# Rescheduling of per-tile gather, transpose, pairwise-product and weight-split work against the dense-layer group order in a DLRM forward kernel

A Trainium2 kernel in raw Bass, reviewed for correctness before it was run.

## The reference

~~~python
import numpy as np
import jax
import jax.numpy as jnp
def _softmax(x, axis=-1):
    return jax.nn.softmax(x, axis=axis)
def _gelu(x):
    return jax.nn.gelu(x, approximate=True)
def _silu(x):
    return jax.nn.silu(x)
def _sigmoid(x):
    return jax.nn.sigmoid(x)
def _layernorm(x, axis=-1, eps=1e-05):
    m = jnp.mean(x, axis=axis, keepdims=True)
    v = jnp.var(x, axis=axis, keepdims=True)
    return (x - m) / jnp.sqrt(v + eps)
def _scatter_add(tgt, idx, src, axis=0):
    return tgt.at[idx].add(src)
def _segment_sum(src, seg, n):
    return jax.ops.segment_sum(src, seg, n)
kernel_name = 'mk_rec_standalone_d1_rec_r8_170cd6'
def setup_inputs(seed: int=0):
    np.random.seed(seed)
    _w = jnp.asarray
    def _rec_inputs():
        import jax
        import jax.numpy as jnp
        _rk = jax.random.key(seed)
        r_numerical = 8.7408e-05 + 1.0001 * jax.random.normal(jax.random.fold_in(_rk, 1), (512, 13), jnp.float32)
        r_cat_features = jnp.stack([jax.random.randint(jax.random.fold_in(jax.random.fold_in(_rk, 2), 0), (512,), 2, 12500, jnp.int32), jax.random.randint(jax.random.fold_in(jax.random.fold_in(_rk, 2), 1), (512,), 1, 99999, jnp.int32), jax.random.randint(jax.random.fold_in(jax.random.fold_in(_rk, 2), 2), (512,), 0, 12500, jnp.int32), jax.random.randint(jax.random.fold_in(jax.random.fold_in(_rk, 2), 3), (512,), 0, 12500, jnp.int32), jax.random.randint(jax.random.fold_in(jax.random.fold_in(_rk, 2), 4), (512,), 10, 99997, jnp.int32), jax.random.randint(jax.random.fold_in(jax.random.fold_in(_rk, 2), 5), (512,), 0, 99993, jnp.int32), jax.random.randint(jax.random.fold_in(jax.random.fold_in(_rk, 2), 6), (512,), 2, 99999, jnp.int32), jax.random.randint(jax.random.fold_in(jax.random.fold_in(_rk, 2), 7), (512,), 1, 99995, jnp.int32), jax.random.randint(jax.random.fold_in(jax.random.fold_in(_rk, 2), 8), (512,), 0, 12500, jnp.int32), jax.random.randint(jax.random.fold_in(jax.random.fold_in(_rk, 2), 9), (512,), 2, 99999, jnp.int32), jax.random.randint(jax.random.fold_in(jax.random.fold_in(_rk, 2), 10), (512,), 0, 99999, jnp.int32), jax.random.randint(jax.random.fold_in(jax.random.fold_in(_rk, 2), 11), (512,), 6, 99999, jnp.int32), jax.random.randint(jax.random.fold_in(jax.random.fold_in(_rk, 2), 12), (512,), 0, 99999, jnp.int32), jax.random.randint(jax.random.fold_in(jax.random.fold_in(_rk, 2), 13), (512,), 3, 99996, jnp.int32), jax.random.randint(jax.random.fold_in(jax.random.fold_in(_rk, 2), 14), (512,), 0, 99999, jnp.int32), jax.random.randint(jax.random.fold_in(jax.random.fold_in(_rk, 2), 15), (512,), 3, 99997, jnp.int32), jax.random.randint(jax.random.fold_in(jax.random.fold_in(_rk, 2), 16), (512,), 0, 99999, jnp.int32), jax.random.randint(jax.random.fold_in(jax.random.fold_in(_rk, 2), 17), (512,), 0, 99998, jnp.int32), jax.random.randint(jax.random.fold_in(jax.random.fold_in(_rk, 2), 18), (512,), 10, 99997, jnp.int32), jax.random.randint(jax.random.fold_in(jax.random.fold_in(_rk, 2), 19), (512,), 0, 99999, jnp.int32), jax.random.randint(jax.random.fold_in(jax.random.fold_in(_rk, 2), 20), (512,), 0, 12500, jnp.int32), jax.random.randint(jax.random.fold_in(jax.random.fold_in(_rk, 2), 21), (512,), 1, 12500, jnp.int32), jax.random.randint(jax.random.fold_in(jax.random.fold_in(_rk, 2), 22), (512,), 1, 99997, jnp.int32), jax.random.randint(jax.random.fold_in(jax.random.fold_in(_rk, 2), 23), (512,), 2, 12500, jnp.int32), jax.random.randint(jax.random.fold_in(jax.random.fold_in(_rk, 2), 24), (512,), 1, 12500, jnp.int32), jax.random.randint(jax.random.fold_in(jax.random.fold_in(_rk, 2), 25), (512,), 2, 99995, jnp.int32)], axis=1)
        return (r_numerical, r_cat_features)
    r_numerical, r_cat_features = _rec_inputs()
    def _L0_rec_setup():
        import jax, jax.numpy as jnp
        import numpy as np
        B = 4096
        NUM_DENSE = 13
        PAD_DENSE = 16
        T = 26
        V = 12500
        E = 128
        BOTTOM_DIMS = [512, 256, 128]
        TOP_DIMS = [1024, 1024, 512, 256, 1]
        N_FEAT = T + 1
        PAIR = N_FEAT * (N_FEAT - 1) // 2
        TOP_IN = PAIR + E
        TOP_PAD = 480
        def _glorot(key, fan_in, fan_out):
            s = np.sqrt(2.0 / (fan_in + fan_out))
            return jax.random.normal(key, (fan_in, fan_out), jnp.float32) * s
        key = jax.random.key(seed)
        ks = jax.random.split(key, 32)
        inp = {'numerical': jax.random.normal(ks[0], (B, NUM_DENSE), jnp.float32), 'cat_features': jax.random.randint(ks[1], (B, T), 0, V, jnp.int32), 'emb_tables': jax.random.normal(ks[2], (T, V, E), jnp.float32) * 0.01}
        d_in = PAD_DENSE
        for i, d in enumerate(BOTTOM_DIMS):
            inp[f'bw{i}'] = _glorot(ks[3 + 2 * i], d_in, d)
            inp[f'bb{i}'] = jax.random.normal(ks[4 + 2 * i], (d,), jnp.float32) * np.sqrt(1.0 / d)
            d_in = d
        d_in = TOP_PAD
        for i, d in enumerate(TOP_DIMS):
            inp[f'tw{i}'] = _glorot(ks[12 + 2 * i], d_in, d)
            inp[f'tb{i}'] = jax.random.normal(ks[13 + 2 * i], (d,), jnp.float32) * np.sqrt(1.0 / d)
            d_in = d
        return inp
    _L0_rec_all = _L0_rec_setup()
    _L0_rec_in = {k: v for k, v in _L0_rec_all.items() if k in ('emb_tables', 'bw0', 'bb0', 'bw1', 'bb1', 'bw2', 'bb2', 'tw0', 'tb0', 'tw1', 'tb1', 'tw2', 'tb2', 'tw3', 'tb3', 'tw4', 'tb4')}
    del _L0_rec_all
    return {'r_numerical': r_numerical, 'r_cat_features': r_cat_features, 'L0_rec_emb_tables': _L0_rec_in['emb_tables'], 'L0_rec_bw0': _L0_rec_in['bw0'], 'L0_rec_bb0': _L0_rec_in['bb0'], 'L0_rec_bw1': _L0_rec_in['bw1'], 'L0_rec_bb1': _L0_rec_in['bb1'], 'L0_rec_bw2': _L0_rec_in['bw2'], 'L0_rec_bb2': _L0_rec_in['bb2'], 'L0_rec_tw0': _L0_rec_in['tw0'], 'L0_rec_tb0': _L0_rec_in['tb0'], 'L0_rec_tw1': _L0_rec_in['tw1'], 'L0_rec_tb1': _L0_rec_in['tb1'], 'L0_rec_tw2': _L0_rec_in['tw2'], 'L0_rec_tb2': _L0_rec_in['tb2'], 'L0_rec_tw3': _L0_rec_in['tw3'], 'L0_rec_tb3': _L0_rec_in['tb3'], 'L0_rec_tw4': _L0_rec_in['tw4'], 'L0_rec_tb4': _L0_rec_in['tb4']}
def reference(r_numerical, r_cat_features, L0_rec_emb_tables, L0_rec_bw0, L0_rec_bb0, L0_rec_bw1, L0_rec_bb1, L0_rec_bw2, L0_rec_bb2, L0_rec_tw0, L0_rec_tb0, L0_rec_tw1, L0_rec_tb1, L0_rec_tw2, L0_rec_tb2, L0_rec_tw3, L0_rec_tb3, L0_rec_tw4, L0_rec_tb4):
    import jax
    import jax.numpy as jnp
    def _L0_rec_ref(numerical, cat_features, emb_tables, bw0, bb0, bw1, bb1, bw2, bb2, tw0, tb0, tw1, tb1, tw2, tb2, tw3, tb3, tw4, tb4):
        import jax, jax.numpy as jnp
        import numpy as np
        B = 4096
        NUM_DENSE = 13
        PAD_DENSE = 16
        T = 26
        V = 12500
        E = 128
        BOTTOM_DIMS = [512, 256, 128]
        TOP_DIMS = [1024, 1024, 512, 256, 1]
        N_FEAT = T + 1
        PAIR = N_FEAT * (N_FEAT - 1) // 2
        TOP_IN = PAIR + E
        TOP_PAD = 480
        def _glorot(key, fan_in, fan_out):
            s = np.sqrt(2.0 / (fan_in + fan_out))
            return jax.random.normal(key, (fan_in, fan_out), jnp.float32) * s
        b = numerical.shape[0]
        x = jnp.pad(numerical, ((0, 0), (0, PAD_DENSE - NUM_DENSE)))
        for w, bias in ((bw0, bb0), (bw1, bb1), (bw2, bb2)):
            x = jax.nn.relu(x @ w + bias)
        bottom_out = x
        emb_out = jax.vmap(lambda tab, idx: tab[idx], in_axes=(0, 1), out_axes=1)(emb_tables, cat_features)
        feats = jnp.concatenate([bottom_out[:, None, :], emb_out], axis=1)
        Z = jnp.einsum('bnd,bmd->bnm', feats, feats)
        iu, ju = jnp.triu_indices(N_FEAT, k=1)
        pair = Z[:, iu, ju]
        x = jnp.concatenate([bottom_out, pair, jnp.zeros((b, TOP_PAD - TOP_IN), feats.dtype)], axis=1)
        tops = ((tw0, tb0), (tw1, tb1), (tw2, tb2), (tw3, tb3), (tw4, tb4))
        for i, (w, bias) in enumerate(tops):
            x = x @ w + bias
            if i < len(tops) - 1:
                x = jax.nn.relu(x)
        return x
    y = _L0_rec_ref(r_numerical, r_cat_features, L0_rec_emb_tables, L0_rec_bw0, L0_rec_bb0, L0_rec_bw1, L0_rec_bb1, L0_rec_bw2, L0_rec_bb2, L0_rec_tw0, L0_rec_tb0, L0_rec_tw1, L0_rec_tb1, L0_rec_tw2, L0_rec_tb2, L0_rec_tw3, L0_rec_tb3, L0_rec_tw4, L0_rec_tb4)
    return y
_drawn_inputs = setup_inputs
def setup_inputs(seed=0):
    import zlib
    import numpy as np
    out = dict(_drawn_inputs(seed))
    spreads = {}
    factors = {}
    for name, (base, spread) in spreads.items():
        noise = np.random.default_rng([zlib.crc32(name.encode()), seed]).standard_normal(out[name].shape)
        drawn = base * np.exp(spread * noise) if base else spread * noise
        out[name] = jnp.asarray(drawn.astype(out[name].dtype))
    for name, factor in factors.items():
        out[name] = (out[name] * factor).astype(out[name].dtype)
    return out
~~~

## The kernel before

This version deadlocked:

~~~text
DeadlockException: Deadlock detected!
simulate(): machine quiescent with 45 timeline(s) still parked — deadlock:
  core 0 I-1829: parked on SemWait { wait: SyncWait { sync_type: semaphore, id: 162, ant_name: Some("group_done"), wait_mode: sem_ge_imm, wait_value: Some(12), wait_reg: None }, receive_overhead_ns: 8 }
  core 0 I-1831: parked on DeviceAcquire { device: Engine { engine: Activation, component: WAIT_STAGE }, role: OTHER, parts: DeviceParts { mask: 65535, mode: 0 } }
  core 0 I-1833: parked on DeviceAcquire { device: Engine { engine: Activation, component: WAIT_STAGE }, role: OTHER, parts: DeviceParts { mask: 65535, mode: 0 } }
  core 0 I-1835: parked on DeviceAcquire { device: Engine { engine: Activation, component: WAIT_STAGE }, role: OTHER, parts: DeviceParts { mask: 65535, mode: 0 } }
  core 0 I-1837: parked on DeviceAcquire { device: Engine { engine: Activation, component: WAIT_STAGE }, role: OTHER, parts: DeviceParts { mask: 65535, mode: 0 } }
  core 0 I-1838: parked on DeviceAcquire { device: Engine { engine: Activation, component: WAIT_STAGE }, role: OTHER, parts: DeviceParts { mask: 65535, mode: 0 } }
  core 0 I-1839: parked on DeviceAcquire { device: Engine { engine: Activation, component: WAIT_STAGE }, role: OTHER, parts: DeviceParts { mask: 65535, mode: 0 } }
  core 0 I-1840: parked on DeviceAcquire { device: Engine { engine: Activation, component: WAIT_STAGE }, role: OTHER, parts: DeviceParts { mask: 65535, mode: 0 } }
[cut]
~~~

~~~python
from contextlib import ExitStack
import concourse.bass as bass
import numpy as np
from concourse import mybir
F32 = mybir.dt.float32
F32R = mybir.dt.float32r
I32 = mybir.dt.int32
U32 = mybir.dt.uint32
ALU = mybir.AluOpType
ACT = mybir.ActivationFunctionType
P = 128
B = 512
E = 128
T = 26
V = 12500
NF = T + 1
NUM_DENSE, PAD_DENSE = 13, 16
TILE = 128
TILES = B // TILE
HALF = 256
HALVES = B // HALF
TOP_PAD = 480
QUAD = 32
WIN = NF // 2
SLOTS = WIN + 1
KT = 4
BOTTOM = [(1, 4), (4, 2), (2, 1), (2, KT)]
TOP = [(KT, 8), (8, 8), (8, 4), (4, 2)]
LAYERS = BOTTOM + TOP + [(2, 1)]
TOP0, TOP1, TOP2, TOP3, LAST = range(len(BOTTOM), len(LAYERS))
BIAS_COLS = [sum(mt for _, mt in LAYERS[:n]) for n in range(len(LAYERS))]
BANK_TABLES = 4
BANKS = -(-T // BANK_TABLES)
GROUP = P // QUAD
DOT_ROWS = (GROUP - 1) * QUAD + NF
CHUNK = 8
CHUNKS = TILE // (GROUP * CHUNK)
W_RING = 4
W_AHEAD = W_RING - 1
ROW_RING = 36
PIECE = 1024
LOADS = [(0, m, 2) for m in range(0, 8, 2)] + [(1, m, 1) for m in range(8)] + [(2, m, 1) for m in range(4)] + [(3, 0, 2)]
def bank_tables(bank):
    return range(bank * BANK_TABLES, min(T, (bank + 1) * BANK_TABLES))
def order():
    groups, pieces, work = [], [], []
    def group(layer, m, at, n, split):
        piece = None
        if split:
            piece = len(pieces)
            pieces.append(dict(layer=layer, m=m, group=len(groups)))
        groups.append(dict(layer=layer, m=m, at=at, n=n, piece=piece,
                           split_result=layer == TOP1 or (split and layer < TOP3)))
        return ("group", len(groups) - 1)
    def layer(n, at, cols, split=False):
        return [group(n, m, at, cols, split) for m in range(LAYERS[n][1])]
    main = [x for n in range(len(BOTTOM)) for x in layer(n, 0, B)]
    for tile in range(2):
        main += layer(TOP0, tile * TILE, TILE) + layer(TOP1, tile * TILE, TILE)
    main += layer(TOP2, 0, HALF, True) + layer(TOP3, 0, HALF, True) + layer(LAST, 0, HALF)
    for n in (TOP0, TOP1, TOP2, TOP3):
        main += layer(n, HALF, HALF, True)
    main += layer(LAST, HALF, HALF)
    side = []
    for b, (first, banks, chunks, pairs) in enumerate(TILE_PLACES):
        side.append((first, ("first", b)))
        side += [(at, ("bank", b * BANKS + j)) for j, at in enumerate(banks)]
        side += [(at, ("chunk", b * CHUNKS + c)) for c, at in enumerate(chunks)]
        side += [(at, ("pairs", b)) for at in pairs]
    side += [(at, ("piece", n)) for n, at in enumerate(PIECE_PLACES)]
    side.sort(key=lambda x: x[0])
    for at, x in enumerate(main):
        work += [y for place, y in side if place == at] + [x]
    return groups, pieces, work
TILE_PLACES = [
    (14, [5, 5, 7, 9, 10, 10, 14], [14, 14, 14, 14], []),
    (14, [14, 14, 19, 23, 25, 26, 27], [28, 29, 29, 29], []),
    (30, [30, 30, 33, 36, 39, 40, 41], [42, 43, 44, 45], [46]),
    (46, [46, 46, 47, 47, 48, 49, 50], [51, 51, 51, 51], [52]),
]
PIECE_PLACES = [31, 34, 37]
def dlrm(nc, cat, dense, emb, bottom_w, top_w, last_w, biases, last_bias, identity, b_mask, out):
    groups, pieces, work = order()
    n_bottom = sum(mt for _, mt in BOTTOM)
    def split_results(i):
        return sum(g["split_result"] for g in groups[:i])
    def writer(g, k, i):
        source = 1 if g["layer"] == 3 else g["layer"] - 1
        return max(n for n in range(i) if groups[n]["layer"] == source and groups[n]["m"] == k)
    ctx = ExitStack()
    with ctx:
        def sb(name, shape, dt=F32):
            return ctx.enter_context(nc.sbuf_tensor(name, shape, dt))
        def sem(name):
            return ctx.enter_context(nc.semaphore(name))
        cat_i = sb("cat_i", [P, TILES * T], I32)
        wrap = sb("wrap", [P, TILES * T])
        row_f = sb("row_f", [P, TILES * T])
        table_base = sb("table_base", [P, TILES * T], I32)
        row_index = sb("row_index", [P, TILES * T], U32)
        rows = sb("rows", [P, ROW_RING, E])
        ident = sb("ident", [P, P])
        mask = sb("mask", [P, WIN, CHUNK], U32)
        bias = sb("bias", [P, BIAS_COLS[LAST]])
        bias_last = sb("bias_last", [1, 1])
        feats = sb("feats", [P, QUAD, GROUP, QUAD])
        bottom_full = sb("bottom_full", [P, B])
        x_dense = bottom_full[0:PAD_DENSE, :]
        pairs = sb("pairs", [P, KT, B])
        pairs_hi = sb("pairs_hi", [P, KT, HALF], F32R)
        pairs_lo = sb("pairs_lo", [P, KT, HALF], F32R)
        plain = sb("plain", [P, 8 * TILE])
        logits = plain[0:1, 0:B]
        split_of = {n: [sb(f"top{n - TOP0}_{part}", [P, LAYERS[n][1] * HALF], F32R) for part in ("hi", "lo")]
                    for n in (TOP0, TOP1, TOP2)}
        full = sb("full", [P, 2, HALF])
        last_x = sb("last_x", [P, 2, HALF])
        raw = [sb(f"raw{n}", [P, mt * kt * P]) for n, (kt, mt) in enumerate(TOP)]
        raw_last = sb("raw_last", [P, 2])
        w_hi = sb("w_hi", [P, W_RING, PIECE], F32R)
        w_lo = sb("w_lo", [P, W_RING, PIECE], F32R)
        bottom_at = [sum(kt * mt * P for kt, mt in BOTTOM[:n]) for n in range(len(BOTTOM) + 1)]
        raw_bottom = raw[2]
        turned = ctx.enter_context(nc.psum_tensor("turned", [P, 2, BANK_TABLES, TILE], F32))
        dots = ctx.enter_context(nc.psum_tensor("dots", [P, 2, CHUNK, P], F32))
        acc = ctx.enter_context(nc.psum_tensor("acc", [P, 2, B], F32))
        cat_loaded, dense_loaded, bias_loaded = sem("cat_loaded"), sem("dense_loaded"), sem("bias_loaded")
        ident_loaded, mask_loaded = sem("ident_loaded"), sem("mask_loaded")
        bottom_loaded = [sem(f"bottom{n}_loaded") for n in range(len(BOTTOM))]
        top_loaded = [sem(f"top{n}_{m}_loaded") for n, m, _ in LOADS]
        last_loaded, bias_last_loaded = sem("last_loaded"), sem("bias_last_loaded")
        gathered = [sem(f"gathered{u}") for u in range(TILES * BANKS)]
        stored = sem("stored")
        base_ready = sem("base_ready")
        index_step = sem("index_step")
        zeroed = sem("zeroed")
        w_hi_ready, w_lo_ready = sem("w_hi_ready"), sem("w_lo_ready")
        group_done = sem("group_done")
        taken = sem("taken")
        lo_ready = sem("lo_ready")
        bank_turned = sem("bank_turned")
        even_moved, odd_moved = sem("even_moved"), sem("odd_moved")
        first_moved = sem("first_moved")
        chunk_done = sem("chunk_done")
        a_moved = sem("a_moved")
        b_moved = sem("b_moved")
        pairs_hi_ready, pairs_lo_ready = sem("pairs_hi_ready"), sem("pairs_lo_ready")
        def result(i):
            g = groups[i]
            layer, m, at, n = g["layer"], g["m"], g["at"], g["n"]
            if g["split_result"]:
                return full[:, split_results(i) % 2, 0:n]
            if layer == 2:
                return bottom_full[:, :]
            if layer in (0, 3):
                return pairs[:, m, :]
            if layer in (1, TOP0):
                return plain[:, m * n:(m + 1) * n]
            assert layer == TOP3
            return last_x[:, m, :]
        def split_result(g):
            hi, lo = split_of[g["layer"]]
            c = g["m"] * HALF + g["at"] % HALF
            return hi[:, c:c + g["n"]], lo[:, c:c + g["n"]]
        def plain_x(g, k):
            layer, at, n = g["layer"], g["at"], g["n"]
            if layer == 0:
                return x_dense
            if layer in (1, TOP0):
                return pairs[:, k, at:at + n]
            if layer == LAST:
                return last_x[:, k, :]
            return plain[:, k * n:(k + 1) * n]
        def split_x(g, k):
            if g["layer"] == TOP0:
                return pairs_hi[:, k, :], pairs_lo[:, k, :]
            hi, lo = split_of[g["layer"] - 1]
            return hi[:, k * HALF:(k + 1) * HALF], lo[:, k * HALF:(k + 1) * HALF]
        def weights(layer, m):
            kt = LAYERS[layer][0]
            if layer < len(BOTTOM):
                at = bottom_at[layer] + m * kt * P
                return raw_bottom[0:PAD_DENSE if layer == 0 else P, at:at + kt * P]
            if layer == LAST:
                return raw_last[:, :]
            return raw[layer - TOP0][:, m * kt * P:(m + 1) * kt * P]
        def weights_loaded(eng, layer, m):
            if layer < len(BOTTOM):
                eng.wait_ge(bottom_loaded[layer], 16)
            elif layer == LAST:
                eng.wait_ge(last_loaded, 16)
            else:
                load = next(x for x, (n, first, count) in enumerate(LOADS)
                            if n == layer - TOP0 and first <= m < first + count)
                eng.wait_ge(top_loaded[load], 16)
        block = ctx.enter_context(nc.Block())
        @block.sync
        def _(sp):
            sp.dma_start(cat_i[:, :], cat).then_inc(cat_loaded, 16)
            sp.wait_ge(zeroed, 1)
            sp.dma_start(x_dense[0:NUM_DENSE, :], dense).then_inc(dense_loaded, 16)
            for n in range(len(BOTTOM)):
                parts = PAD_DENSE if n == 0 else P
                c = slice(bottom_at[n], bottom_at[n + 1])
                sp.dma_start(raw_bottom[0:parts, c], bottom_w[0:parts, c]).then_inc(bottom_loaded[n], 16)
                if n == 0:
                    sp.dma_start(bias[:, :], biases).then_inc(bias_loaded, 16)
            sp.dma_start(ident[:, :], identity).then_inc(ident_loaded, 16)
            sp.dma_start(mask[:, :, :], b_mask).then_inc(mask_loaded, 16)
            for x, (n, m, count) in enumerate(LOADS):
                if x >= 2:
                    sp.wait_ge(gathered[x - 2], 16 * len(bank_tables((x - 2) % BANKS)))
                if (n, m) == (2, 0):
                    sp.wait_ge(group_done, n_bottom)
                size = TOP[n][0] * P
                c = slice(m * size, (m + count) * size)
                sp.dma_start(raw[n][:, c], top_w[n][:, c]).then_inc(top_loaded[x], 16)
            sp.dma_start(raw_last[:, :], last_w).then_inc(last_loaded, 16)
            sp.dma_start(bias_last[:, :], last_bias).then_inc(bias_last_loaded, 16)
            sp.wait_ge(taken, len(groups))
            sp.dma_start(out, logits).then_inc(stored, 16)
            sp.wait_ge(stored, 16)
        @block.gpsimd
        def _(pool):
            nc.gpsimd.iota(table_base[:, :].rearrange("p (b t) -> p b t", b=TILES),
                           pattern=[[0, TILES], [V, T]], base=0, channel_multiplier=0).then_inc(base_ready, 1)
            pool.wait_ge(index_step, 3)
            for b in range(TILES):
                for j in range(BANKS):
                    last = b * T + max(bank_tables(j)) - ROW_RING
                    if last >= 0:
                        pool.wait_ge(bank_turned, last // T * BANKS + last % T // BANK_TABLES + 1)
                    for t in bank_tables(j):
                        c = b * T + t
                        pool.indirect_dma_start(
                            rows[:, c % ROW_RING, :], None, emb,
                            bass.IndirectOffsetOnAxis(ap=row_index[:, c:c + 1], axis=0),
                        ).then_inc(gathered[b * BANKS + j], 16)
        @block.tensor
        def _(pe):
            def plain_group(i):
                g = groups[i]
                kt = LAYERS[g["layer"]][0]
                w = weights(g["layer"], g["m"])
                cols = P if g["layer"] < LAST else 1
                weights_loaded(pe, g["layer"], g["m"])
                if g["layer"] == 0:
                    pe.wait_ge(dense_loaded, 16)
                if i >= 2:
                    pe.wait_ge(taken, i - 1)
                if g["layer"] == TOP0:
                    pe.wait_ge(b_moved, (g["at"] // TILE + 1) * CHUNKS)
                for k in range(kt):
                    if g["m"] == 0 and g["layer"] not in (0, TOP0):
                        pe.wait_ge(taken, writer(g, k, i) + 1)
                    mm = pe.matmul(acc[0:cols, i % 2, 0:g["n"]], w[:, k * cols:(k + 1) * cols], plain_x(g, k),
                                   start=k == 0, stop=k == kt - 1)
                mm.then_inc(group_done, 1)
            def split_group(i):
                g = groups[i]
                kt = LAYERS[g["layer"]][0]
                slot = g["piece"] % W_RING
                pe.wait_ge(w_hi_ready, g["piece"] + 1)
                pe.wait_ge(w_lo_ready, g["piece"] + 1)
                pe.wait_ge(taken, i - 1)
                if g["layer"] == TOP0:
                    pe.wait_ge(pairs_hi_ready, 2)
                    pe.wait_ge(pairs_lo_ready, 2)
                for k in range(kt):
                    hi, lo = split_x(g, k)
                    wh = w_hi[:, slot, k * P:(k + 1) * P]
                    wl = w_lo[:, slot, k * P:(k + 1) * P]
                    if g["m"] == 0 and g["layer"] > TOP0:
                        pe.wait_ge(taken, writer(g, k, i) + 1)
                    pe.matmul(acc[:, i % 2, 0:HALF], wh, hi, start=k == 0, stop=False)
                    pe.matmul(acc[:, i % 2, 0:HALF], wl, hi, start=False, stop=False)
                    if g["m"] == 0 and g["layer"] > TOP0:
                        pe.wait_ge(lo_ready, split_results(writer(g, k, i) + 1))
                    mm = pe.matmul(acc[:, i % 2, 0:HALF], wh, lo, start=False, stop=k == kt - 1)
                mm.then_inc(group_done, 1)
            def bank(u):
                b, j = divmod(u, BANKS)
                pe.wait_ge(gathered[u], 16 * len(bank_tables(j)))
                if u == 0:
                    pe.wait_ge(ident_loaded, 16)
                if u >= 2:
                    pe.wait_ge(odd_moved if u % 2 else even_moved, u // 2)
                for t in bank_tables(j):
                    tr = pe.transpose(turned[:, u % 2, t % BANK_TABLES, :], rows[:, (b * T + t) % ROW_RING, :], ident[:, :])
                tr.then_inc(bank_turned, 1)
            def chunk(n):
                b, c = divmod(n, CHUNKS)
                if c == 0:
                    done = (b + 1) * BANKS
                    pe.wait_ge(even_moved, (done + 1) // 2)
                    pe.wait_ge(odd_moved, done // 2)
                    pe.wait_ge(first_moved, b + 1)
                if n >= 2:
                    pe.wait_ge(b_moved, n - 1)
                for x in range(CHUNK):
                    i = c * CHUNK + x
                    mm = pe.matmul(dots[0:DOT_ROWS, n % 2, x, 0:GROUP * NF],
                                   feats[:, i, :, :].rearrange("p s f -> p (s f)")[:, 0:DOT_ROWS], feats[:, i, :, 0:NF],
                                   start=True, stop=True)
                mm.then_inc(chunk_done, 1)
            for what, *n in work:
                if what == "group" and groups[n[0]]["piece"] is None:
                    plain_group(*n)
                elif what == "group":
                    split_group(*n)
                elif what == "bank":
                    bank(*n)
                elif what == "chunk":
                    chunk(*n)
        @block.scalar
        def _(act):
            def split_piece(n):
                if n >= len(pieces):
                    return
                p = pieces[n]
                size = LAYERS[p["layer"]][0] * P
                weights_loaded(act, p["layer"], p["m"])
                if n >= W_RING:
                    act.wait_ge(group_done, pieces[n - W_RING]["group"] + 1)
                    act.wait_ge(w_lo_ready, n - W_RING + 1)
                nc.scalar.copy(w_hi[:, n % W_RING, 0:size], weights(p["layer"], p["m"])).then_inc(w_hi_ready, 1)
            def take(i):
                g = groups[i]
                n = g["n"]
                if g["piece"] is not None:
                    split_piece(g["piece"] + W_AHEAD)
                act.wait_ge(group_done, i + 1)
                if g["layer"] == LAST:
                    act.wait_ge(bias_last_loaded, 16)
                    nc.scalar.activation(logits[:, g["at"]:g["at"] + n], acc[0:1, i % 2, 0:n],
                                         ACT.Identity, bias=bias_last[:, 0:1]).then_inc(taken, 1)
                    return
                if i == 0:
                    act.wait_ge(bias_loaded, 16)
                col = BIAS_COLS[g["layer"]] + g["m"]
                if g["split_result"]:
                    if split_results(i) >= 2:
                        act.wait_ge(lo_ready, split_results(i) - 1)
                    nc.scalar.activation(split_result(g)[0], acc[:, i % 2, 0:n], ACT.Relu, bias=bias[:, col:col + 1])
                nc.scalar.activation(result(i), acc[:, i % 2, 0:n], ACT.Relu, bias=bias[:, col:col + 1])\
                  .then_inc(taken, 1)
            def move_bank(u):
                b, j = divmod(u, BANKS)
                if u % 2:
                    return
                if b > 0:
                    act.wait_ge(chunk_done, b * CHUNKS)
                act.wait_ge(bank_turned, u + 1)
                if u == 0:
                    act.wait_ge(zeroed, 2)
                w = len(bank_tables(j))
                f = 1 + j * BANK_TABLES
                nc.scalar.copy(feats[:, :, :, f:f + w].rearrange("d i s n -> d n s i"),
                               turned[:, u % 2, 0:w, :].rearrange("d n (s i) -> d n s i", s=GROUP))\
                  .then_inc(even_moved, 1)
            def move_chunk(n):
                b, c = divmod(n, CHUNKS)
                act.wait_ge(chunk_done, n + 1)
                for s in range(GROUP):
                    src = dots[QUAD * s:QUAD * s + NF, n % 2, :, s * NF:(s + 1) * NF].rearrange("p i c -> p c i")
                    at = b * TILE + s * QUAD + c * CHUNK
                    for q in range(3):
                        nc.scalar.copy(pairs[QUAD * q:QUAD * q + NF, :, at:at + CHUNK], src[:, q * KT:(q + 1) * KT, :])
                    nc.scalar.copy(pairs[QUAD * 3:QUAD * 3 + NF, 0, at:at + CHUNK], src[:, 3 * KT, :])
                    nc.scalar.copy(pairs[QUAD * 3:QUAD * 3 + WIN, 1, at:at + CHUNK], src[0:WIN, NF - 1, :])\
                      .then_inc(a_moved, 1)
            def split_pairs(b):
                act.wait_ge(b_moved, (b + 1) * CHUNKS)
                c = b % 2 * TILE
                nc.scalar.copy(pairs_hi[:, :, c:c + TILE], pairs[:, :, b * TILE:(b + 1) * TILE]).then_inc(pairs_hi_ready, 1)
            for what, *n in work:
                if what == "group":
                    take(*n)
                elif what == "pairs":
                    split_pairs(*n)
                elif what == "bank":
                    move_bank(*n)
                elif what == "chunk":
                    move_chunk(*n)
                elif what == "piece":
                    split_piece(*n)
        @block.vector
        def _(dve):
            def lo_piece(n):
                if n >= len(pieces):
                    return
                p = pieces[n]
                size = LAYERS[p["layer"]][0] * P
                if n >= W_RING:
                    dve.wait_ge(group_done, pieces[n - W_RING]["group"] + 1)
                dve.wait_ge(w_hi_ready, n + 1)
                nc.vector.tensor_tensor(w_lo[:, n % W_RING, 0:size], weights(p["layer"], p["m"]),
                                        w_hi[:, n % W_RING, 0:size].bitcast(F32), ALU.subtract)\
                  .then_inc(w_lo_ready, 1)
            def lo_result(i):
                g = groups[i]
                if g["piece"] is not None:
                    lo_piece(g["piece"] + W_AHEAD)
                if g["split_result"]:
                    hi, lo = split_result(g)
                    dve.wait_ge(taken, i + 1)
                    nc.vector.tensor_tensor(lo, result(i), hi.bitcast(F32), ALU.subtract).then_inc(lo_ready, 1)
            def indices():
                dve.wait_ge(cat_loaded, 16)
                nc.vector.tensor_scalar(wrap[:, :], cat_i[:, :], 0.0, float(V), ALU.is_lt, ALU.mult).then_inc(index_step, 1)
                dve.wait_ge(index_step, 1)
                nc.vector.scalar_tensor_tensor(out=row_f[:, :], in0=cat_i[:, :], scalar=float(V - 1), in1=wrap[:, :],
                                               op0=ALU.min, op1=ALU.add).then_inc(index_step, 1)
                dve.wait_ge(base_ready, 1)
                dve.wait_ge(index_step, 2)
                nc.vector.scalar_tensor_tensor(out=row_index[:, :], in0=row_f[:, :], scalar=0.0, in1=table_base[:, :],
                                               op0=ALU.max, op1=ALU.add).then_inc(index_step, 1)
            def move_first(b):
                if b > 0:
                    dve.wait_ge(chunk_done, b * CHUNKS)
                dve.wait_ge(taken, n_bottom)
                nc.vector.tensor_copy(feats[:, :, :, 0].rearrange("d i s -> d s i"),
                                      bottom_full[:, b * TILE:(b + 1) * TILE].rearrange("d (s i) -> d s i", s=GROUP))\
                  .then_inc(first_moved, 1)
            def move_bank(u):
                b, j = divmod(u, BANKS)
                if u % 2 == 0:
                    return
                if b > 0:
                    dve.wait_ge(chunk_done, b * CHUNKS)
                dve.wait_ge(bank_turned, u + 1)
                w = len(bank_tables(j))
                f = 1 + j * BANK_TABLES
                nc.vector.tensor_copy(feats[:, :, :, f:f + w].rearrange("d i s n -> d n s i"),
                                      turned[:, u % 2, 0:w, :].rearrange("d n (s i) -> d n s i", s=GROUP))\
                  .then_inc(odd_moved, 1)
            def move_chunk(n):
                b, c = divmod(n, CHUNKS)
                if n == 0:
                    dve.wait_ge(mask_loaded, 16)
                for s in range(GROUP):
                    dve.wait_ge(a_moved, n * GROUP + s + 1)
                    src = dots[QUAD * s:QUAD * s + NF, n % 2, :, s * NF + WIN:(s + 1) * NF].rearrange("p i c -> p c i")
                    at = b * TILE + s * QUAD + c * CHUNK
                    for q in range(P // QUAD):
                        w = min(KT, WIN - q * KT)
                        last = nc.vector.copy_predicated(
                            pairs[QUAD * q:QUAD * q + NF, 0:w, at:at + CHUNK],
                            mask[QUAD * q:QUAD * q + NF, q * KT:q * KT + w, :],
                            src[:, q * KT:q * KT + w, :])
                last.then_inc(b_moved, 1)
            def lo_pairs(b):
                dve.wait_ge(pairs_hi_ready, b - 1)
                c = b % 2 * TILE
                nc.vector.tensor_tensor(pairs_lo[:, :, c:c + TILE], pairs[:, :, b * TILE:(b + 1) * TILE],
                                        pairs_hi[:, :, c:c + TILE].bitcast(F32), ALU.subtract)\
                  .then_inc(pairs_lo_ready, 1)
            nc.vector.memset(x_dense, 0.0).then_inc(zeroed, 1)
            indices()
            nc.vector.memset(feats[:, :, :, NF:QUAD], 0.0).then_inc(zeroed, 1)
            for what, *n in work:
                if what == "group":
                    lo_result(*n)
                elif what == "pairs":
                    lo_pairs(*n)
                elif what == "first":
                    move_first(*n)
                elif what == "bank":
                    move_bank(*n)
                elif what == "chunk":
                    move_chunk(*n)
                elif what == "piece":
                    lo_piece(*n)
def first_top_rows():
    rows = np.full((KT, P), -1)
    free = np.ones((KT, P), bool)
    pair = {}
    for at, (i, j) in enumerate(zip(*np.triu_indices(NF, k=1))):
        pair[i, j] = pair[j, i] = E + at
    for k in range(SLOTS):
        t, q = k % KT, k // KT
        for r in range(NF if k < WIN else WIN):
            free[t, QUAD * q + r] = False
            c = NF - 1 if k == WIN else k if k < r <= k + WIN else k + WIN
            if r != k:
                rows[t, QUAD * q + r] = pair[r, c]
    places = np.argwhere(free)
    for n, (t, p) in zip([*range(E), TOP_PAD - 1], places):
        rows[t, p] = n
    assert sorted(rows[rows >= 0]) == list(range(TOP_PAD))
    return rows
def by_output_tile(w, kt):
    n = w.shape[1]
    return np.ascontiguousarray(w.reshape(kt, P, n // P, P).transpose(1, 2, 0, 3).reshape(P, -1))
def kernel(**inputs):
    import concourse.bacc as bacc
    from concourse.bass_utils import run_bass_kernel_spmd
    a = {k.replace("L0_rec_", ""): np.asarray(v) for k, v in inputs.items()}
    nc = bacc.Bacc("TRN2", target_bir_lowering=False, num_devices=1)
    arrays = {}
    def dram(name, x):
        arrays[name] = np.ascontiguousarray(x)
        return nc.dram_tensor(name, x.shape, mybir.dt.from_np(x.dtype), kind="ExternalInput").ap()
    rows = first_top_rows().ravel()
    tw0 = np.zeros((KT * P, a["tw0"].shape[1]), np.float32)
    tw0[rows >= 0] = a["tw0"][rows[rows >= 0]]
    tops = [tw0] + [a[f"tw{n}"] for n in (1, 2, 3)]
    is_bottom = (rows >= 0) & (rows < E)
    bw3 = np.zeros((a["bw2"].shape[0], KT * P), np.float32)
    bw3[:, is_bottom] = a["bw2"][:, rows[is_bottom]]
    bb3 = np.zeros(KT * P, np.float32)
    bb3[is_bottom] = a["bb2"][rows[is_bottom]]
    bw0 = np.zeros((P, BOTTOM[0][1] * P), np.float32)
    bw0[0:PAD_DENSE] = a["bw0"]
    bottom_w = np.concatenate([bw0, by_output_tile(a["bw1"], 4), by_output_tile(a["bw2"], 2), by_output_tile(bw3, 2)],
                              axis=1)
    biases = [a["bb0"], a["bb1"], a["bb2"], bb3, a["tb0"], a["tb1"], a["tb2"], a["tb3"]]
    b_mask = np.ones((P, WIN, CHUNK), np.uint32)
    for q in range(P // QUAD):
        for k in range(WIN):
            b_mask[QUAD * q + k + 1:QUAD * q + k + 1 + WIN, k] = 0
    args = [
        dram("cat", a["r_cat_features"].reshape(TILES, TILE, T).transpose(1, 0, 2).reshape(TILE, TILES * T)),
        dram("dense", a["r_numerical"].T),
        dram("emb", a["emb_tables"].reshape(T * V, E)),
        dram("bottom_w", bottom_w),
        [dram(f"top_w{n}", by_output_tile(w, TOP[n][0])) for n, w in enumerate(tops)],
        dram("last_w", a["tw4"].reshape(2, P).T),
        dram("biases", np.concatenate([x.reshape(-1, P).T for x in biases], axis=1)),
        dram("last_bias", a["tb4"].reshape(1, 1)),
        dram("identity", np.eye(P, dtype=np.float32)),
        dram("b_mask", b_mask),
    ]
    out = nc.dram_tensor("out", (B, 1), F32, kind="ExternalOutput").ap()
    dlrm(nc, *args, out.rearrange("b o -> o b"))
    r = run_bass_kernel_spmd(nc, [arrays], core_ids=[0])
    return r.results[0]["out"]
~~~

## The change

The kernel runs a DLRM forward pass for 512 samples on hand-synchronised engines. `order()` builds one shared work list: matmul groups form the main sequence, and embedding banks, pairwise chunks, pair splits and weight pieces are placed between them. The bottom network now has 11 groups, because one pass over all 512 columns also writes the bottom features into the free positions of `pairs`. This edit moves every placement at or after the old boundary three groups earlier, so each tile's pairwise work comes before the groups that use it.

~~~diff
--- before.py
+++ after.py
@@ -72,14 +72,14 @@
     for at, x in enumerate(main):
         work += [y for place, y in side if place == at] + [x]
     return groups, pieces, work
 TILE_PLACES = [
-    (14, [5, 5, 7, 9, 10, 10, 14], [14, 14, 14, 14], []),
-    (14, [14, 14, 19, 23, 25, 26, 27], [28, 29, 29, 29], []),
-    (30, [30, 30, 33, 36, 39, 40, 41], [42, 43, 44, 45], [46]),
-    (46, [46, 46, 47, 47, 48, 49, 50], [51, 51, 51, 51], [52]),
+    (11, [5, 5, 7, 9, 10, 10, 11], [11, 11, 11, 11], []),
+    (11, [11, 11, 16, 20, 22, 23, 24], [25, 26, 26, 26], []),
+    (27, [27, 27, 30, 33, 36, 37, 38], [39, 40, 41, 42], [43]),
+    (43, [43, 43, 44, 44, 45, 46, 47], [48, 48, 48, 48], [49]),
 ]
-PIECE_PLACES = [31, 34, 37]
+PIECE_PLACES = [28, 31, 34]
 def dlrm(nc, cat, dense, emb, bottom_w, top_w, last_w, biases, last_bias, identity, b_mask, out):
     groups, pieces, work = order()
     n_bottom = sum(mt for _, mt in BOTTOM)
     def split_results(i):
~~~

## The check

The check is the build for the chip, then a run in the instruction-level simulator with its race detector on. The run must end, and the outputs must be finite and agree with the reference within bounds. The ways it can end:

A. it passes
B. a data race: two accesses to the same memory (SBUF, PSUM or DRAM) that nothing orders, a PSUM bank conflict among them
C. a semaphore race: a wait that different increments can meet, or an increment or clear that is not ordered with a wait and can change what the wait sees
D. deadlock or hang: instructions wait on each other for ever, whether the build finds the cycle, the simulator stops, or the run times out
E. NaN or inf turns up in an output or on the way
F. wrong values: finite, but they differ from the reference by more than the check allows
G. a read of memory that was never written or still holds another tile's data, or an access out of bounds
H. the build refuses the kernel: no space, an operand or instruction that the hardware rules do not allow, or a check of the builder such as low-precision accumulation
I. the chip stops the program with an error

## The review, before the run

**Group numbers.** `BOTTOM` gives 4+2+1+4 = 11 groups, numbers 0–10.
- Tile 0 has TOP0 in 11–18 and TOP1 in 19–26. Tile 1 has 27–34 and 35–42.
- Half 0 has TOP2 in 43–46, TOP3 in 47–48 and LAST in 49.
- Half 1 has TOP0 in 50–57, TOP1 in 58–65, TOP2 in 66–69, TOP3 in 70–71 and LAST in 72.

**The old hang.** Group 11 waits `b_moved >= 4`, but chunks 0–3 sat at place 14. ACT therefore parked on `group_done >= 12`. The chunks now sit at 11, before `main[11]`.

**Order at each boundary.** The sort is stable.
- Place 11: first 0, bank 6, chunks 0–3, first 1, banks 7 and 8, group 11.
- Chunks 4–7 are at 25–26, before group 27, which needs `b_moved >= 8`.
- Place 43: pairs 2, first 3, banks 21 and 22, group 43.
- Chunks 12–15 are at 48 and pairs 3 at 49, before group 50, which needs both pair semaphores at 2.

**Bank counts.** Chunk 0 of a tile waits even/odd moves of 4/3, 7/7, 11/10 and 14/14. All those banks come earlier in the list. `move_first(b)` and `move_bank` wait `chunk_done >= b * CHUNKS`, and those chunks also come earlier.

**SP and Pool cycles.**
- Load x waits `gathered[x - 2]`, at most bank 14. Bank 14's gather needs `bank_turned >= 5`, and nine banks are turned before group 11.
- TOP1 m=7 needs load 11, hence bank 9, hence `bank_turned >= 1`.
- Tile 3's last gather needs 18. Bank index 17 is at place 33 and bank 27 at 47.
- The raw[2] load waits `group_done` 11, so the aliased bottom weights (2816 of 4096 columns) are finished with.

**Weight ring.** Pieces 0–2 are at 28, 31 and 34. `take` of piece p splits p+3 and waits only for the group of piece p-1. Overwriting `w_hi` also waits `w_lo_ready`. No cycle.

**`pairs`.**
- Layer 3 writes all 128 partitions and 512 columns in groups 7–10. Group 11's own `taken` wait is 10, which leaves group 10's write uncovered.
- DVE's `move_first` waits `taken >= n_bottom` before any `b_moved`, which closes that gap.
- DVE's predicated copies follow `a_moved`.
- `lo_pairs` reads DVE-written data, and the path b_moved → ACT → pairs_hi_ready orders that read.

**PSUM.** `turned`, `dots` and `acc` use 2+4+2 = 8 banks.
- `acc` reuse waits `taken >= i-1`, and `turned` reuse waits `u // 2` moves.
- `dots` reuse waits `b_moved >= n-1`.
- ACT and DVE read the same `dots` banks, but DVE enters quadrant s only after that quadrant's `a_moved`. The Trainium skill's page "PSUM — Partial Sum Buffer" allows different quadrants of one bank at once.

**Other reuse.**
- `plain`: logits overwrite it only after group 49; TOP1's last read is group 42, and half 1's TOP0 does not write it.
- `full`: ACT waits `lo_ready >= s-1`.
- `last_x` and `split_of`: rewritten only after a later `group_done`.
- `feats` padding: the memset reaches PE through both `zeroed >= 2` and `first_moved`.
- `rows` ring: the `bank_turned` formula covers the last of the 36 reused slots.

**Semaphores.** Each counter has one incrementing engine. Each `gathered[u]` belongs to one bank and is waited at its full count. SP's wait `taken >= 73` matches one increment per group.

**Layout and numerics.** Pair rows use Z[r,k] for k<r<=k+13, otherwise Z[r,k+13], and the mask matches. The 148 free positions hold 128 bottom features and one zero row; the remainder have zero weights. Row indices stay below 2^24. The three-product hi/lo scheme is unchanged.

**Build.** The emitted instructions are the same as in the version that reached the simulator; only their order differs. SBUF use is about 207,950 bytes per partition, under the roughly 208 KiB usable in the Trainium skill's page "SBUF — State Buffer".

**Least trust.** `move_chunk` deserves the least. ACT and DVE share `dots` banks by quadrant, and several writes rely on the semaphore of a later instruction on the same engine. The previous run stopped before any chunk, so its trace gives no evidence here. The order still holds on paper.

Chances: A 0.84, B 0.06, C 0.01, D 0.02, E 0.005, F 0.04, G 0.01, H 0.01, I 0.005.

Forecast: A.

## The result

The version passed the check.

## Why

**What the earlier run shows.** The trace has the Activation engine parked on `group_done` with `wait_value: Some(12)`. In that version group 11 came earlier in the work list than bank 6 and chunks 0–3, which stood at place 14.
- On PE, group 11 waits `pe.wait_ge(b_moved, (g["at"] // TILE + 1) * CHUNKS)`, which is 4.
- Those increments come from DVE's `move_chunk`, which needs ACT's `a_moved`, which needs PE's `chunk_done`.
- PE issues those chunks only after group 11, and ACT stands in `take(11)`. PE was therefore waiting for work behind itself.

The printed trace is cut before any PE or DVE line, so their positions come from the code.

**Why tile 0 now runs.** Place 11 is the only place that works for chunks 0–3.
- Later than 11, group 11 waits for them as before.
- At 10, chunk 0 would wait `first_moved`, and `move_first` waits `dve.wait_ge(taken, n_bottom)`, which is 11. `take(10)` would then stand behind that chunk on ACT. That is another hang (not run).

**The other boundaries.**
- Chunks 4–7 at 25 and 26 precede group 27, which needs `b_moved >= 8`. Left at 28 and 29, they would hang it (not run).
- Pairs 3 at 49 precedes group 50, which waits `pe.wait_ge(pairs_hi_ready, 2)`. Left at 52, PE would stop at group 50 (not run).
- The pieces at 28, 31 and 34 precede group 43. The old 31, 34 and 37 do too, so by the code that shift is not needed for the run to end (not run).

**`pairs`.** Layer 3 fills all partitions in groups 7–10, and the chunk copies then write over part of that. The wait `act.wait_ge(chunk_done, n + 1)` orders them. Chunk 0 on PE waits `first_moved`, which follows `taken >= 11`. The same chain covers group 11, whose own `taken` wait reaches only 10. With a smaller count in `move_first`, the chain through `first_moved` alone would not show this; chunk 0's wait on `even_moved`, whose fourth increment is ACT's `move_bank(6)` after `take(10)`, still would.

**`feats`.** There is one copy. Writers for tile b wait `chunk_done >= b * CHUNKS`, so tile 1's moves, listed after chunks 0–3, cannot overwrite columns still being read.

**PSUM.** `dots` reuse waits `b_moved >= n - 1`. ACT and DVE share a `dots` bank only in different quadrants, since DVE waits `a_moved` for each s. With one wait per chunk for only the first s, DVE could enter a quadrant that ACT is still reading.

**Feeds.** The waits in SP and Pool reach at most `bank_turned >= 5` for the weight loads and 18 for the last gather. Both are met earlier in the list.

**What decides, and what stays open.** The pass settles that this order ends, with no race reported and values within bounds. No run isolates one placement, so which shifts were necessary rests on the counts above. Neither run says anything about speed.

## On a chip

No chip run is shown. ACT and DVE can read different quadrants of one `dots` bank at the same time, which the Trainium skill's page "PSUM — Partial Sum Buffer" reports clean on trn2, while several ACT and DVE writes are signalled only by a later instruction of the same engine, as the code shows. Whether the chip treats every such write as the simulator does is not shown here.

## The review in hindsight

The review was right. The deciding step was to renumber the groups from `BOTTOM` (4+2+1+4 = 11) and set each shifted place against the group whose wait it feeds: chunks at 11 against group 11, at 25 and 26 against group 27, and pairs 3 at 49 against group 50. It also saw that the `taken` wait of group 11 stops one short, and found the chain through `move_first` that covers the gap.

It checked that the chunks come early enough, but not in so many words that they do not come too early. Chunk 0 depends on `taken >= n_bottom`, so by the code place 10 would also have hung (not run). The counts it printed contain that bound, so this is a gap in the account and not in the forecast.

The place it named as least trusted, `move_chunk`, held in the run.

## What to carry to other kernels

When in-order engines walk one shared work list by position, a change in how many items a stage has moves every later position, and each hand-written place must be counted again. For each wait, check both ends: whether the work that feeds it comes earlier on each engine that does part of it, and whether that work itself waits for something listed after it. A place can have a window of exactly one position, as chunks 0–3 have here by the code's own waits.
